# A change to a kernel

A Trainium2 kernel in raw Bass. Each change is traced through the code before it is run; then its result is given, and at the end why.

## The inputs

The reference program's inputs, by name, type and shape:

~~~text
L0_attn_X: float32 [1, 1024, 256]
L0_attn_Wq: float32 [256, 256]
L0_attn_Wk: float32 [256, 64]
L0_attn_Wv: float32 [256, 64]
L0_attn_Wo: float32 [256, 256]
L0_ffn_gate_weight: float32 [16, 256]
L0_ffn_expert_bias: float32 [16]
L0_ffn_gate_proj: float32 [16, 128, 256]
L0_ffn_up_proj: float32 [16, 128, 256]
L0_ffn_down_proj: float32 [16, 256, 128]
L0_ffn_shared_gate: float32 [128, 256]
L0_ffn_shared_up: float32 [128, 256]
L0_ffn_shared_down: float32 [256, 128]
L0_c: float32 [1, 256]
L0_wmod: float32 [256, 1536]
L1_attn_Wq: bfloat16 [4, 256, 256]
L1_attn_bq: bfloat16 [4, 256]
L1_attn_Wk: bfloat16 [4, 256, 256]
L1_attn_bk: bfloat16 [4, 256]
L1_attn_Wv: bfloat16 [4, 256, 256]
L1_attn_bv: bfloat16 [4, 256]
L1_attn_Wo: bfloat16 [4, 256, 256]
L1_attn_bo: bfloat16 [4, 256]
L1_ffn_gate_w: float32 [64, 256]
L1_ffn_gate_bias: float32 [64]
L1_ffn_w1: float32 [64, 64, 256]
L1_ffn_w2: float32 [64, 256, 64]
L1_ffn_shared_up: float32 [256, 256]
L1_ffn_shared_down: float32 [256, 256]
L1_c: float32 [1, 256]
L1_wmod: float32 [256, 1536]
~~~

## The kernel

This version passes the check below. Parts that the changes do not touch are left out, as marked.

~~~python
import concourse.bass as bass
from concourse import mybir
from concourse.alu_op_type import AluOpType as ALU
from contextlib import ExitStack
import itertools
import numpy as np
F32 = mybir.dt.float32
F32R = mybir.dt.float32r
BF16 = mybir.dt.bfloat16
I32 = mybir.dt.int32
ACT = mybir.ActivationFunctionType
AX = mybir.AxisListType
P = 128
T = 1024
D = 256
NJ = T // P
NC = D // P
HALF = 512
NH = T // HALF
BANKS = 8
EPS = 1e-5
HEADS, KV_HEADS, DH = 32, 8, 8
GQ = HEADS // KV_HEADS
QUAD = 32
M_HI, M_LO = 3 * DH, 3 * DH + 1
# ... lines 26 to 31 left out
class Order:
    def __init__(self, eng, sem):
        self.eng, self.sem, self.done, self.peak = eng, sem, 0, 0
    def mark(self, ins):
        ins.then_inc(self.sem, 1)
        self.done = self.done + 1
        return ins
    def settle(self):
        self.eng.wait_ge(self.sem, self.done)
# ... lines 41 to 43 left out
class Chip:
    def __init__(self, nc, ctx):
        self.nc, self.ctx = nc, ctx
        self.ps = ctx.enter_context(nc.psum_tensor("ps", [P, BANKS, HALF], F32))
        self.xT = self.sb("xT", [P, NC, T])
        self.h_hi = self.sb("h_hi", [P, NC, T], F32R)
        self.h_lo = self.sb("h_lo", [P, NC, T], F32R)
        self.ident = self.sb("ident", [P, P])
        self.mods = [self.sb(f"mod{i}", [P, 12]) for i in range(2)]
        self.part_sems = [self.sem("ln_" + s) for s in
# ... lines 54 to 58 left out
    def sem(self, name):
        return self.ctx.enter_context(self.nc.semaphore(name))
# ... lines 61 to 68 left out
class Modulation:
    loaded = False
    def __init__(self, nc, chip, ctx, layer, c_cols, wmod):
        n = f"mo{layer}_"
        self.nc, self.chip, self.mod, self.c_cols, self.wmod = nc, chip, chip.mods[layer], c_cols, wmod
# ... lines 74 to 77 left out
        self.raw = chip.sb(n + "raw", [P, 6 * NC], ctx=ctx)
        self.w_in, self.c_done, self.act_done, self.mm_done, self.kept, self.ready, self.order_sem = (
            chip.sem(n + s) for s in ("w_in", "c_in", "act", "mm", "kept", "ready", "ord"))
# ... lines 81 to 96 left out
    def keep(self, act, bank):
        act.wait_ge(self.mm_done, 1)
        self.nc.scalar.activation(self.raw[:], self.chip.ps[:, bank, 0:6 * NC], ACT.Copy).then_inc(self.kept, 1)
    def columns(self, dve, source, done):
        nc, tmp = self.nc, self.tmp
        order = Order(dve, self.order_sem)
# ... lines 103 to 115 left out
def first_load(nc, chip, x, ident, others, att):
    with ExitStack() as ctx:
        xt = chip.sb("x_tok", [P, NJ, D], ctx=ctx)
        x_in = [chip.sem(f"fl_x{i}") for i in range(NH)]
        id_in, turned = (chip.sem("fl_" + s) for s in ("id", "turned"))
# ... lines 121 to 152 left out
    def __init__(self, chip, ctx, name, xn=None, hf=None, pair=None):
# ... lines 154 to 170 left out
class NormPart:
    STATS, INVERT = 9, 2 + 3 * RSQRT_STEPS
    def __init__(self, nc, chip, tiles, layer, shift, scale, half, token_banks, back_banks, inverts=1):
        self.nc, self.chip, self.layer, self.shift, self.scale, self.half = nc, chip, layer, shift, scale, half
# ... lines 175 to 183 left out
        (self.tok_ready, self.rstd_ready, self.xn_act, self.xn_dve, self.back_ready,
         self.hi_ready, self.hf_ready, self.lo_ready, self.order_sem) = chip.part_sems
    def order(self, dve):
        order = Order(dve, self.order_sem)
# ... lines 188 to 234 left out
    def scale_dve(self, dve):
        for j in (2, 3):
            self.nc.vector.tensor_scalar(self.xn[:, j, :], self.tokens(j), self.mv[:, j, 0:1], self.rstd[:, j:j + 1],
                                         ALU.subtract, ALU.mult).then_inc(self.xn_dve, 1)
# ... lines 239 to 247 left out
    def finish_act(self, act):
        chip, nc = self.chip, self.nc
# ... lines 250 to 256 left out
        for c in range(NC):
            if c:
                act.wait_ge(self.hf_ready, self.k + 1)
            nc.scalar.activation(chip.h_hi[:, c, self.columns()], self.hf[:, c, :], ACT.Copy).then_inc(self.hi_ready, 1)
    def finish_scale(self, dve):
        chip, nc = self.chip, self.nc
# ... lines 263 to 268 left out
    def finish_low(self, dve):
        chip, nc = self.chip, self.nc
        for c in range(NC):
# ... lines 272 to 274 left out
            nc.vector.tensor_tensor(chip.h_lo[:, c, self.columns()], self.hf[:, c, :],
                                    chip.h_hi[:, c, self.columns()].bitcast(F32), ALU.subtract)\
                .then_inc(self.lo_ready, 1)
    def done(self, eng):
        eng.wait_ge(self.lo_ready, NC * self.k + NC)
# ... lines 280 to 314 left out
def three_parts(pe_out, nc, w_hi, w_lo, m_hi, m_lo, chunks, opens=True, closes=True):
    n = 3 * len(chunks)
    i = 0
    for k in chunks:
        for w, m in ((w_hi, m_hi), (w_hi, m_lo), (w_lo, m_hi)):
            last = nc.tensor.matmul(pe_out, w(k), m(k), start=(opens and i == 0), stop=(closes and i == n - 1))
            i += 1
    return last
class Attention0Weights:
    loaded = True
    def __init__(self, nc, chip, ctx, wq, wk, wv, output, rep_q, rep_k, lanes):
        self.nc = nc
        self.sources = (wq, 0, D), (wk, D, D + 64), (wv, D + 64, D + 128)
        self.constants = rep_q, rep_k, lanes
        self.raw = chip.sb("ap_w", [P, NC, D + 2 * 64], ctx=ctx)
        self.wd = [chip.sb(f"ap_wd{i}", [P, NC, 5, 2, 64], F32R, ctx) for i in range(2)]
        self.wv = [chip.sb(f"ap_wv{i}", [P, NC, 64], F32R, ctx) for i in range(2)]
        self.rk = output.out[:, 0:4, :].rearrange("p j (g n) -> p (j g) n", n=P)
        self.rk_r = chip.sb("ap_rk_r", [P, KV_HEADS, P], F32R, ctx)
        self.rq = chip.sb("ap_rq", [P, 2, P], ctx=ctx)
        self.lane = chip.sb("ap_lane", [P, 2], ctx=ctx)
        self.w_in, self.c_in, self.w_split, self.r_ready, self.v_zeroed, self.order_sem = (
            chip.sem("ap_" + s) for s in ("w", "c", "split", "r", "vz", "sord"))
    def load(self, sp):
        rep_q, rep_k, lanes = self.constants
        for w, a, b in self.sources:
            sp.dma_start(self.raw[:, :, a:b], w.rearrange("(k p) n -> p k n", p=P)).then_inc(self.w_in, 16)
# ... lines 342 to 344 left out
    def split(self, pool, repq_r, id_r, ident):
        nc, order = self.nc, Order(pool, self.order_sem)
        pool.wait_ge(self.w_in, 48)
        wide = [self.raw[:, k, 0:5 * 64].rearrange("p (t n) -> p t n", t=5).unsqueeze(2).to_broadcast([P, 5, 2, 64])
                for k in range(NC)]
        v = self.raw[:, :, 5 * 64:6 * 64]
        for k in range(NC):
            order.mark(nc.gpsimd.tensor_copy(self.wd[0][:, k], wide[k]))
        order.link(nc.gpsimd.tensor_copy(self.wv[0][:], v))
        for k in range(NC):
            order.mark(nc.gpsimd.tensor_tensor(self.wd[1][:, k], wide[k], self.wd[0][:, k].bitcast(F32),
                                               ALU.subtract))
        order.settle()
        nc.gpsimd.tensor_tensor(self.wv[1][:], v, self.wv[0][:].bitcast(F32), ALU.subtract)\
# ... lines 359 to 365 left out
class Attention0:
    loaded = True
    KREPS = 4
    def __init__(self, nc, chip, ctx, wq, wk, wv, output, rep_q, rep_k, lanes):
        self.nc, self.chip, self.output = nc, chip, output
        self.qT = chip.sb("a_qT", [P, 5, T], F32R, ctx)
        self.krep = chip.sb("a_krep", [P, self.KREPS, T], F32R, ctx)
        self.vall = chip.sb("a_vall", [P, KV_HEADS, NJ, QUAD], ctx=ctx)
        self.repq_r = chip.sb("a_repq_r", [P, 2, P], F32R, ctx)
        self.id_r = chip.sb("a_id_r", [P, P], F32R, ctx)
        self.kk = [chip.sb(f"a_kk{i}", [P, GQ, T], F32R, ctx) for i in range(2)]
        self.zeroed, self.kk_done = (chip.sem("a_" + s) for s in ("zeroed", "kk_done"))
        self.weights = Attention0Weights(nc, chip, ctx, wq, wk, wv, output, rep_q, rep_k, lanes)
    def clear_some(self, dve):
        self.nc.vector.memset(self.kk[0][:].bitcast(mybir.dt.uint32), 0).then_inc(self.zeroed, 1)
    def clear_rest(self, pool):
        self.nc.gpsimd.memset(self.vall[:], 0.0).then_inc(self.weights.v_zeroed, 1)
        self.nc.gpsimd.memset(self.kk[1][:].bitcast(mybir.dt.uint32), 0).then_inc(self.zeroed, 1)
        pool.wait_ge(self.weights.v_zeroed, 1)
        self.nc.gpsimd.memset(self.vall[:, :, :, DH:DH + 1], 1.0).then_inc(self.zeroed, 1)
    def load(self, sp):
        self.weights.load(sp)
        self.output.load(sp)
    def split(self, pool):
        self.weights.split(pool, self.repq_r, self.id_r, self.chip.ident)
        self.output.split(pool, self.nc.gpsimd)
# ... lines 392 to 398 stand in the diff
    SCALE = float(DH) ** -0.5
    BLOCKS, BLOCKS_Q = GQ * NJ, GQ * NH
    SCORE_BANKS, MAX_BANKS, MAX_SIZE, PVB = (0, 2), (4, 6), (2, 1), 7
    QA_STEP, QB_STEP, TURN_STEP = 3, 6, 4
    TURN_LAST, OUT_TURN, OUT_PRODUCTS = 3, 4, 6
    ao = att.output
    with ExitStack() as ctx:
        qT, krep, vall, repq_r, id_r, out, kk = att.qT, att.krep, att.vall, att.repq_r, att.id_r, att.output.out, att.kk
        weights = att.weights
        wd, wvp, rk_r, lane = weights.wd, weights.wv, weights.rk_r, weights.lane
        hi = chip.sb("ap_hi", [P, 2, HALF], F32R, ctx)
        qa = chip.sb("ac_qa", [P, 2, HALF], F32R, ctx)
        qb = chip.sb("ac_qb", [P, 2, HALF], F32R, ctx)
        probs = chip.sb("ac_p", [P, SLOTS, GQ, HALF], ctx=ctx)
        ot = chip.sb("ac_ot", [P, 2, HALF], ctx=ctx)
        part = chip.sb("ac_mxp", [P, 2, BLOCKS], ctx=ctx)
# ... lines 415 to 423 stand in the diff
            return u // NH, u % NH
        def head_of(pair, tile):
            return pair + 2 * tile
# ... lines 427 to 434 stand in the diff
        def s_take(key):
# ... lines 436 to 451 stand in the diff
                s_take(("rep", AT_KEYS[i]))
            if i in AT_JOB:
                s_take(("job", AT_JOB[i]))
        s_take(("qb", 0))
        for u in range(UNITS):
            for kt in range(STEPS):
                if kt == REP_STEP and u % NH == 0 and KREPS <= u // NH + 3 < KV_HEADS:
                    s_take(("rep", u // NH + 3))
                if kt == QA_STEP and u + 2 < UNITS:
                    s_take(("qa", u + 2))
                if kt == QB_STEP and u + 1 < UNITS:
                    s_take(("qb", u + 1))
                for pair in range(2):
                    s_take((u, kt, pair))
        m_place = {}
        def m_until(blocks):
            taken = []
            done = m_until.blocks
            while done < min(blocks, UNITS * BLOCKS):
                n = len(m_place)
                size = min(MAX_SIZE[n % 2], BLOCKS - done % BLOCKS)
                m_place[done] = n, size
                taken.append(done)
                done += size
# ... lines 476 to 488 stand in the diff
        def maxima_of(u):
# ... lines 490 to 495 stand in the diff
                n, slot, before, job = s_place[key]
                if before:
                    pe.wait_ge(score_free, before)
                if job:
                    pe.wait_ge(job_done, job)
                return SCORE_BANKS[slot]
            def m_bank(key):
                n, _ = m_place[key]
# ... lines 504 to 524 stand in the diff
                for j in range(NJ):
                    last = nc.tensor.transpose(ps[:, bank, j * width:(j + 1) * width],
                                               vT[:, j // 4, (j % 4) * P:(j % 4 + 1) * P],
                                               chip.ident[0:width, 0:width])
                last.then_inc(score_full, 1)
            def keys(g):
                bank = s_bank(("rep", g))
                if g == 0:
                    pe.wait_ge(weights.r_ready, 1)
                    pe.wait_ge(job_done, NH)
                for half in range(NH):
                    last = nc.tensor.matmul(ps[:, bank + half, :], rk_r[:, g, :],
                                            qT[:, 4, half * HALF:(half + 1) * HALF], start=True, stop=True)
# ... lines 538 to 544 stand in the diff
            def spread_q_max(u):
                g, qh = group_of(u)
                bank = s_bank(("qb", u))
                pe.wait_ge(m_ready, u + 1)
                nc.tensor.matmul(ps[:, bank, :], repq_r[:, g % 2, :], qT[:, g // 2, qh * HALF:(qh + 1) * HALF],
                                 start=True, stop=False)
                for q in range(4):
                    last = nc.tensor.matmul(ps[:, bank, q * P:(q + 1) * P], m4[:, u % 2, q, :], id_r[:],
                                            start=False, stop=(q == 3))
                last.then_inc(score_full, 1)
            def max_blocks(x):
                bank = m_bank(x)
                for i in range(m_place[x][1]):
                    u, p = divmod(x + i, BLOCKS)
                    g, qh = group_of(u)
                    j, pair, half, tile = p // BLOCKS_Q, p // (2 * NH) % 2, p // 2 % NH, p % 2
                    h, rows = head_of(pair, tile), tile_rows(tile)
                    if p == 0:
                        pe.wait_ge(score_free, s_place["qa", u][0] + 1)
                    if qh == 0 and j == 0 and half == 0:
                        pe.wait_ge(att.kk_done, g * GQ + 2 * pair + tile + 1)
                    last = nc.tensor.matmul(ps[:, bank + i, :], qa[rows, u % 2, j * P:(j + 1) * P],
                                            kk[g % 2][rows, h, half * HALF:(half + 1) * HALF], start=True, stop=True)
                last.then_inc(max_full, 1)
            def scores(u, kt, pair, first):
                bank = s_bank((u, kt, pair))
                if kt == 0 and pair == 0:
                    pe.wait_ge(score_free, s_place["qb", u][0] + 1)
                for tile in (first, 1 - first):
# ... lines 574 to 577 left out
                last.then_inc(score_full, 1)
            def values(step):
                if step < 0:
                    return
                u, kt = divmod(step, STEPS)
                pe.wait_ge(score_free, exps_done(u, kt))
                if kt == 0 and u:
                    pe.wait_ge(o_out, u)
                for h in range(GQ):
                    last = nc.tensor.matmul(ps[h * QUAD:(h + 1) * QUAD, PVB, :], vall[:, group_of(u)[0], kt, :],
                                            probs[:, step % SLOTS, h, :], start=(kt == 0), stop=(kt == STEPS - 1),
                                            skip_group_check=True)
                last.then_inc(pv_mm, 1)
            def turn(u):
                pe.wait_ge(o_out, u + 1)
                bank = m_bank(("turn", u))
                for q in range(4):
                    last = nc.tensor.transpose(ps[:, bank, q * P:(q + 1) * P], ot[:, u % 2, q * P:(q + 1) * P],
# ... lines 596 to 617 stand in the diff
                for kt in range(STEPS):
                    if kt == turn_step(u) and u:
                        turn(u - 1)
                    if kt == REP_STEP and ("rep", u // NH + 3) in s_place and u % NH == 0 and u // NH + 3 >= KREPS:
                        keys(u // NH + 3)
                    if kt == QA_STEP and u + 2 < UNITS:
                        spread_q(u + 2)
                    if kt == QB_STEP and u + 1 < UNITS:
                        spread_q_max(u + 1)
                    blocks = step_blocks[u, kt]
                    tile = 1
                    for x in blocks[0:1]:
                        max_blocks(x)
                        tile = (x + m_place[x][1] - 1) % 2
                    scores(u, kt, 0, 1 - tile)
                    for x in blocks[1:2]:
# ... lines 634 to 638 left out
                    if u == UNITS - 1 and kt == OUT_TURN:
                        pe.wait_ge(max_free, m_place["turn", u - 1][0] + 1)
# ... lines 641 to 643 left out
                    values(u * STEPS + kt - LAG)
            ao.done(pe, 0)
            norm.turn_in(pe)
            for step in range(UNITS * STEPS - LAG, UNITS * STEPS):
                values(step)
            turn(UNITS - 1)
        @block.scalar
        def _(act):
            def keep_q(dst, kind, u):
                n, slot, _, _ = s_place[kind, u]
                act.wait_ge(score_full, n + 1)
                nc.scalar.activation(dst[:, u % 2, :], ps[:, SCORE_BANKS[slot], :], ACT.Copy).then_inc(score_free, 1)
            def values_out(u):
                act.wait_ge(pv_mm, (u + 1) * STEPS)
                if u >= 2:
                    act.wait_ge(max_full, m_place["turn", u - 2][0] + 1)
                nc.scalar.activation(ot[:, u % 2, :], ps[:, PVB, :], ACT.Copy).then_inc(o_out, 1)
            def keep_hi(k):
# ... lines 662 to 669 stand in the diff
                if g >= KREPS:
                    act.wait_ge(att.kk_done, (g - KREPS + 1) * GQ)
                bank = SCORE_BANKS[slot]
                nc.scalar.activation(krep[:, g % KREPS, :].rearrange("p (h n) -> p h n", h=NH), ps[:, bank:bank + NH, :],
                                     ACT.Identity, bias=lane[:, 1:2]).then_inc(score_free, 1)
            def keep_v():
                n, slot, _, _ = s_place["v", 0]
                act.wait_ge(score_full, n + 1)
                bank = SCORE_BANKS[slot]
                nc.scalar.activation(vT, ps[0:KV_HEADS * DH, bank:bank + NH, :], ACT.Copy).then_inc(score_free, 1)
            def keep_v_turned():
                n, slot, _, _ = s_place["v turned", 0]
                act.wait_ge(score_full, n + 1)
                nc.scalar.activation(vall[:, :, :, 0:DH].rearrange("p g j d -> p j g d"),
# ... lines 684 to 694 stand in the diff
                    keep_v()
                if i == AT_V_TURNED:
# ... lines 697 to 704 stand in the diff
                    step = u * STEPS + kt
                    if kt == REP_STEP and ("rep", u // NH + 3) in s_place and u % NH == 0 and u // NH + 3 >= KREPS:
                        keep_keys(u // NH + 3)
                    if kt == QA_STEP and u + 2 < UNITS:
                        keep_q(qa, "qa", u + 2)
                    if kt == QB_STEP and u + 1 < UNITS:
                        keep_q(qb, "qb", u + 1)
                    if step >= SLOTS:
                        act.wait_ge(pv_mm, step - SLOTS + 1)
                    for pair in range(2):
                        n, slot, _, _ = s_place[u, kt, pair]
                        bank = SCORE_BANKS[slot]
                        act.wait_ge(score_full, n + 1)
                        nc.scalar.activation(probs[:, step % SLOTS, pair::2, :], ps[:, bank:bank + 2, :], ACT.Exp,
                                             scale=SCALE).then_inc(score_free, 1)
                    if kt == LAG - 1 and u:
# ... lines 721 to 723 left out
        def _(dve):
            order = Order(dve, order_sem)
            def join(k):
                t, half = JOBS[k]
                dve.wait_ge(score_free, s_place["job", k][0] + 1)
                nc.vector.scalar_tensor_tensor(qT[:, t, half * HALF:(half + 1) * HALF],
                                               hi[:, k % 2, :].bitcast(F32), lane[:, 0:1],
                                               ps[:, SCORE_BANKS[s_place["job", k][1]], :],
                                               ALU.mult, ALU.add).then_inc(job_done, 1)
            def find_max(x):
                u, p = divmod(x, BLOCKS)
# ... lines 735 to 737 left out
                dve.wait_ge(max_full, n + 1)
                nc.vector.tensor_reduce(flat[:, p:p + size], ps[:, bank:bank + size, :], AX.X, ALU.max)\
                    .then_inc(max_free, 1)
                if p + size == BLOCKS:
                    split_max(u, n + 1)
            def split_max(u, found):
                dve.wait_ge(max_free, found)
# ... lines 745 to 747 left out
                if u >= 2:
                    dve.wait_ge(score_full, s_place["qb", u - 2][0] + 1)
                by_pair = m4q[:, u % 2].rearrange("p q (t h) r -> p q h t r", t=2)
                negated = nm[:, u % 2].rearrange("p j (h t) -> p j h t", t=2)
                hi = by_pair[:, :, :, :, M_HI]
                order.link(nc.vector.tensor_copy(hi, negated))
                nc.vector.tensor_tensor(by_pair[:, :, :, :, M_LO], negated, hi.bitcast(F32), ALU.subtract)\
                    .then_inc(m_ready, 1)
            def outputs(u):
                g, qh = group_of(u)
                n, _ = m_place["turn", u]
                dve.wait_ge(max_full, n + 1)
                turned = ps[:, MAX_BANKS[n % 2], :].rearrange("p (q h r) -> p q h r", q=4, h=GQ)
                order.link(nc.vector.reciprocal(rinv[:, u % 2], turned[:, :, :, DH]))
                cols = out[:, qh * 4:(qh + 1) * 4, g * (GQ * DH):(g + 1) * (GQ * DH)]
                nc.vector.tensor_tensor(cols.rearrange("p q (h d) -> p q h d", h=GQ), turned[:, :, :, 0:DH],
                                        rinv[:, u % 2].unsqueeze(3).to_broadcast([P, 4, GQ, DH]), ALU.mult)\
# ... lines 765 to 776 stand in the diff
                        outputs(u - 1)
                    for x in step_blocks[u, kt]:
                        find_max(x)
            ao.keep_hi(dve, nc.vector.tensor_copy, 0, T_BANKS)
            ao.keep_lo(dve, 0, T_BANKS)
            ao.residual(dve, 0, M_BANKS)
            norm.stats(dve)
# ... lines 784 to 792 stand in the diff
                for h in (0, 2, 1, 3):
                    rows = slice(h * QUAD, (h + 1) * QUAD)
                    nc.gpsimd.tensor_copy(kk[g % 2][rows, h, :], krep[rows, g % KREPS, :]).then_inc(att.kk_done, 1)
class Attention0Output:
    def __init__(self, nc, chip, ctx, wo):
        self.nc, self.chip, self.wo = nc, chip, wo
        self.out = chip.sb("a_out", [P, NJ, D], ctx=ctx)
        self.w_hi, self.w_lo = (chip.sb("ao_w" + s, [P, NC, D], F32R, ctx)[:] for s in "hl")
        self.hf = chip.sb("ao_hf", [P, NC, HALF], ctx=ctx)
        self.w_raw = self.hf[:, 0, :].rearrange("p (k n) -> p k n", k=NC)
        self.w_in, self.w_split, self.turned, self.hi_done, self.lo_done, self.mm, self.added, self.order_sem = (
            chip.sem("ao_" + s) for s in ("wi", "ws", "turned", "hi", "lo", "mm", "add", "ord"))
    def load(self, sp):
        sp.dma_start(self.w_raw, self.wo.rearrange("(k p) n -> p k n", p=P)).then_inc(self.w_in, 16)
    def split(self, eng, ops):
        order = Order(eng, self.order_sem)
        eng.wait_ge(self.w_in, 16)
        order.link(ops.tensor_copy(self.w_hi, self.w_raw))
        ops.tensor_tensor(self.w_lo, self.w_raw, self.w_hi.bitcast(F32), ALU.subtract).then_inc(self.w_split, 1)
    def columns(self, half):
        return slice(half * HALF, (half + 1) * HALF)
# ... lines 814 to 819 left out
    def keep_hi(self, eng, copy, half, banks):
        for c in range(NC):
            eng.wait_ge(self.turned, half * NC + c + 1)
            copy(self.chip.h_hi[:, c, self.columns(half)], self.chip.ps[:, banks[c], :]).then_inc(self.hi_done, 1)
    def keep_lo(self, dve, half, banks):
        for c in range(NC):
            dve.wait_ge(self.hi_done, half * NC + c + 1)
            self.nc.vector.tensor_tensor(self.chip.h_lo[:, c, self.columns(half)], self.chip.ps[:, banks[c], :],
                                         self.chip.h_hi[:, c, self.columns(half)].bitcast(F32), ALU.subtract)\
                .then_inc(self.lo_done, 1)
    def product(self, pe, half, c, banks):
        cols = self.columns(half)
        pe.wait_ge(self.w_split, 1)
        pe.wait_ge(self.lo_done, (half + 1) * NC)
        three_parts(self.chip.ps[:, banks[c], :], self.nc,
                    lambda k: self.w_hi[:, k, c * P:(c + 1) * P], lambda k: self.w_lo[:, k, c * P:(c + 1) * P],
                    lambda k: self.chip.h_hi[:, k, cols], lambda k: self.chip.h_lo[:, k, cols],
                    range(NC)).then_inc(self.mm, 1)
    def residual(self, dve, half, banks):
        for c in range(NC):
            cols = self.columns(half)
            dve.wait_ge(self.mm, half * NC + c + 1)
            self.nc.vector.scalar_tensor_tensor(self.chip.xT[:, c, cols], self.chip.ps[:, banks[c], :],
                                                mod_col(self.chip, 0, 2, c), self.chip.xT[:, c, cols],
                                                ALU.mult, ALU.add).then_inc(self.added, 1)
    def done(self, eng, half):
        eng.wait_ge(self.added, (half + 1) * NC)
def attention0_output(nc, chip, ao, parts, beside, exp, T_BANKS, M_BANKS):
    with nc.Block() as block:
# ... lines 849 to 876 left out
        def _(act):
            ao.keep_hi(act, lambda dst, src: nc.scalar.activation(dst, src, ACT.Copy), 1, T_BANKS)
# ... lines 879 to 881 left out
class Router:
    loaded = False
    BANK = 6
    def __init__(self, nc, chip, ctx, tag, gate_w, gate_b, tri, n_experts, n_groups, top_groups, top_k, scaling):
        self.nc, self.chip, self.sources, E, G = nc, chip, (gate_w, gate_b, tri), n_experts, n_groups
# ... lines 887 to 890 left out
        self.raw, self.hi, self.lo = sb("w", [P, NC, E]), sb("wh", [P, NC, E], F32R), sb("wl", [P, NC, E], F32R)
        self.bias, self.tri = sb("b", [P, E]), sb("tri", [P, G, G])
        (self.w_in, self.b_in, self.w_split, self.split_order, self.logit_mm, self.sig_done, self.score_turned,
         self.bias_added, self.kept, self.cw_ready, self.turned, self.ready, self.order_sem) = (
            chip.sem(n + s) for s in ("w", "b", "ws", "so", "lg", "sg", "st", "ba", "kp", "cwr", "tu", "rdy", "ord"))
        self.name = n
    def extend(self, ctx):
        chip, E, G = self.chip, self.E, self.G
# ... lines 899 to 909 left out
    def load(self, sp):
        gate_w, gate_b, tri = self.sources
        E, G = self.E, self.G
        sp.dma_start(self.raw[:], gate_w.rearrange("(k p) n -> p k n", p=P)).then_inc(self.w_in, 16)
        sp.dma_start(self.bias[:], gate_b.rearrange("(a e) -> a e", a=1).to_broadcast([P, E])).then_inc(self.b_in, 16)
        sp.dma_start(self.tri[:], tri[:, 0:G, 0:G]).then_inc(self.b_in, 16)
    def split(self, pool):
        order = Order(pool, self.split_order)
        pool.wait_ge(self.w_in, 16)
        order.link(self.nc.gpsimd.tensor_copy(self.hi[:], self.raw[:]))
        self.nc.gpsimd.tensor_tensor(self.lo[:], self.raw[:], self.hi[:].bitcast(F32), ALU.subtract)\
            .then_inc(self.w_split, 1)
    def logits(self, pe, half):
        chip, E = self.chip, self.E
        pe.wait_ge(self.w_split, 1)
        cols = slice(half * HALF, (half + 1) * HALF)
        three_parts(chip.ps[0:E, self.BANK + half, :], self.nc,
# ... lines 927 to 953 left out
    def choose(self, dve, between):
# ... lines 955 to 960 left out
        order = Order(dve, self.order_sem)
# ... lines 962 to 971 left out
        for lv in range(1, len(top)):
            hi, lo = top[lv - 1][0], top[lv - 1][1]
# ... lines 974 to 1027 left out
        for half in range(NH):
# ... lines 1029 to 1031 left out
class Experts:
    loaded = False
    RAWS, CWS = 2, 4
    def __init__(self, nc, chip, ctx, tag, source, gated, n_plain, n_experts, slots, lag, looped, early, turn_after,
                 tail_ups, tail_downs, hold=None):
        self.nc, self.chip, self.source, self.gated = nc, chip, source, gated
# ... lines 1038 to 1048 left out
        self.raw = [chip.sb(f"{n}raw{i}", [P, self.wall], ctx=ctx) for i in range(self.RAWS)]
# ... lines 1050 to 1054 left out
        self.zero = chip.sb(n + "zero", [P, 1], ctx=ctx)
        self.w_in = [chip.sem(f"{n}win{i}") for i in range(self.RAWS)]
        self.w_split, self.down_mm, self.order_sem = (chip.sem(n + s) for s in ("ws", "dm", "po"))
# ... lines 1058 to 1061 left out
    def up_index(self, e, half):
        NP, first = self.n_plain, self.n_units - self.tail_ups
# ... lines 1064 to 1068 left out
    def down_index(self, d, half):
        NP, first = self.n_plain, self.n_units - self.tail_downs
# ... lines 1071 to 1081 left out
    def load_unit(self, sp, e, i, pos):
        slot, _ = self.place(i, pos, self.RAWS)
        if pos >= self.RAWS:
            sp.wait_ge(self.w_split, e - (self.RAWS - 1))
        sp.dma_start(self.raw[slot][:], self.source[e]).then_inc(self.w_in[slot], 16)
    def split_unit(self, pool, order, e, i, pos):
        nc = self.nc
        raw_slot, round_ = self.place(i, pos, self.RAWS)
        slot, _ = self.place(i, pos, self.slots)
        raw, w_hi, w_lo = self.raw[raw_slot], self.w_hi[slot], self.w_lo[slot]
# ... lines 1092 to 1098 left out
        nc.gpsimd.tensor_tensor(w_lo[:], raw[:], w_hi[:].bitcast(F32), ALU.subtract).then_inc(self.w_split, 1)
# ... lines 1100 to 1105 left out
    def split(self, pool):
        order = Order(pool, self.order_sem)
# ... lines 1108 to 1110 left out
def experts(nc, chip, tag, exp, layer, router, begun, next_parts, beside=(), mod=None, out=None, a=None):
    NP, LAG, S, PRE, STATIC, CWS = exp.n_plain, exp.lag, exp.slots, exp.ahead, exp.static, exp.CWS
# ... lines 1113 to 1117 left out
    with ExitStack() as ctx:
# ... lines 1119 to 1128 left out
        first_mm, up_mm, a_done, t_done, hf_done, hh_done, hl_done, cw_out, added = (
            chip.sem(n + s) for s in ("fm", "um", "a", "t", "hf", "hh", "hl", "cwo", "add"))
        cw_in = [chip.sem(f"{n}cwi{i}") for i in range(CWS)]
        if out is not None:
            turned, kept, kept_dve, stored = (chip.sem("s_" + s) for s in ("turned", "kept", "kd", "stored"))
            dst = out.rearrange("a (j p) d -> p (a j) d", p=P)
        block = ctx.enter_context(nc.Block())
        def load_weights(sp, c, i, pos):
            slot, _ = exp.place(i, pos, CWS, NP)
            if pos - NP >= CWS:
                sp.wait_ge(hf_done, c * 2 - (2 * (NP + CWS) - 2))
            if gated:
                sp.dma_start(cwb[:, slot].rearrange("p h n -> p (h n)"), cw_dram[c - NP].unsqueeze(0).to_broadcast([P, T]))\
                    .then_inc(cw_in[slot], 32)
            else:
                for k in range(2):
                    sp.dma_start(cwb[k * 64:(k + 1) * 64, slot].rearrange("p h n -> p (h n)"),
                                 cw_dram[c * 2 + (k - 2 * NP)].unsqueeze(0).to_broadcast([64, T])).then_inc(cw_in[slot], 16)
# ... lines 1147 to 1160 left out
        def _(sp):
            for e in range(exp.early + exp.RAWS, PRE + 1):
                exp.load_unit(sp, e, 0, e)
            for half in range(NH):
                cols = slice(half * HALF, (half + 1) * HALF)
                sp.wait_ge(router.ready, half + 1)
                sp.dma_start(cw_dram[:, cols], router.cwT[:, cols]).then_inc(cw_out, 16)
# ... lines 1168 to 1192 left out
        def low_part(eng, op, v, ring, source, hl_free):
            eng.wait_ge(hh_done, v + 1)
            if hl_free:
                eng.wait_ge(down_mm, v - (RINGS - 1))
            op(hl[:, ring, :], source, hh[:, ring, :].bitcast(F32), ALU.subtract).then_inc(hl_done, 1)
        @block.gpsimd
        def _(pool):
            order = Order(pool, exp.order_sem)
# ... lines 1201 to 1215 left out
        def _(pe):
            def up_of(e, slot, half, u, parity, waits):
                cols = slice(half * HALF, (half + 1) * HALF)
# ... lines 1219 to 1231 left out
            def down_of(slot, half, v, ring, first=False, last=False):
# ... lines 1233 to 1240 left out
                for c in range(NC):
                    mm = product(c, w_hi, hl, False, last)
                mm.then_inc(down_mm, 1)
# ... lines 1244 to 1288 left out
            if TU:
                first, second = n_units - 2, n_units - 1
# ... lines 1291 to 1318 left out
        def _(act):
            def up_values(u, slot, half, parity, a_waits, t_waits, t_free):
# ... lines 1321 to 1326 left out
                if not gated:
# ... lines 1328 to 1330 left out
                    nc.scalar.activation(t[:, slot, half, :], a[:, parity, :], ACT.Square).then_inc(t_done, 1)
# ... lines 1332 to 1334 left out
            def high_part(v, ring, source, wait_on, count, hh_free):
# ... lines 1336 to 1338 left out
                nc.scalar.activation(hh[:, ring, :], source, ACT.Copy).then_inc(hh_done, 1)
# ... lines 1340 to 1391 left out
            if TU:
                first, second = n_units - 2, n_units - 1
# ... lines 1394 to 1405 left out
            else:
# ... lines 1407 to 1412 left out
                for half, i in ((0, 0), (0, 1), (1, 1)):
                    act.wait_ge(turned, half * 2 + i + 1)
                    nc.scalar.activation(*out_tile(half, i), ACT.Copy).then_inc(kept, 1)
        @block.vector
        def _(dve):
            def gate(u, slot, half, parity, t_waits, t_free):
# ... lines 1419 to 1438 left out
            def low(d, half):
                v = exp.down_index(d, half)
                low_part(dve, nc.vector.tensor_tensor, v, v % RINGS, hf[:, v % RINGS, :], v >= RINGS)
# ... lines 1442 to 1452 left out
            def residual(half):
                d, cols = exp.down_index(n_units - 1, half), slice(half * HALF, (half + 1) * HALF)
# ... lines 1455 to 1487 left out
            if TU:
                first, second = n_units - 2, n_units - 1
# ... lines 1490 to 1529 left out
class Attention1Weights:
    loaded = False
    SCALE = float(D) ** -0.5
    def __init__(self, nc, chip, ctx, matrices, biases):
        self.nc, self.matrices, self.biases = nc, matrices, biases
        self.raw = chip.sb("b_wraw", [P, 4, NC, D], BF16, ctx)
        self.b_raw = chip.sb("b_braw", [P, 4, LAYERS, NC], BF16, ctx)
        self.w = chip.sb("b_w", [P, 2, NC, D], F32R, ctx)
        self.w_in, self.vo_in, self.b_in, self.w_ready = (chip.sem("b_" + s) for s in ("win", "voin", "bin", "wok"))
# ... lines 1539 to 1551 left out
    def split(self, pool):
        pool.wait_ge(self.w_in, 32)
        self.nc.gpsimd.tensor_copy(self.w[:, 1], self.raw[:, 1]).then_inc(self.w_ready, 1)
        self.nc.gpsimd.tensor_scalar(self.w[:, 0], self.raw[:, 0], self.SCALE, None, ALU.mult).then_inc(self.w_ready, 1)
def attention1(nc, chip, weights, before, after, router, exp, qk):
    ps = chip.ps
# ... lines 1558 to 1560 left out
    T_BANK, O_BANK = 4, 6
    FOLD_STEP = 4
    FIRST, SECOND = 0, 2
    SLOTS = 3
    with ExitStack() as ctx:
# ... lines 1566 to 1584 left out
        (bv_ready, vo_mm, vo_hi_done, vo_lo_done, b_ready, pj_mm, pj_hi, pj_lo, v_mm, v_his, v_los, s_mm, s_max, s_exp,
         s_norm, t_mm, t_hi, t_lo, o_mm, o_hi, o_lo, osem) = (
            chip.sem("b_" + s) for s in names)
# ... lines 1588 to 1613 left out
        def _(pe):
# ... lines 1615 to 1645 left out
            def layer(i, last_layer):
# ... lines 1647 to 1670 left out
                def values(half, c, first=0, last=NJ):
# ... lines 1672 to 1680 left out
                    mm = three_parts(ps[:, O_BANK + c, :], nc,
                                     lambda k: v_hi[:, k, cc], lambda k: v_lo[:, k, cc],
                                     lambda k: pt_hi[:, k, halfcols(half)], lambda k: pt_lo[:, k, halfcols(half)],
                                     chunks, opens=(first == 0), closes=(last == NJ))
                    if last == NJ:
                        mm.then_inc(o_mm, 1)
# ... lines 1687 to 1736 left out
        def _(act):
            def take_weights(m, scale, sem):
                nc.scalar.activation(w[:, m], w_raw[:, m], ACT.Copy, scale=scale).then_inc(sem, 1)
# ... lines 1740 to 1748 left out
            def keep_v(half, i):
                for bank in range(2):
                    act.wait_ge(v_mm, i * VB + (half * 2 + bank + 1))
                    j = half * 4 + bank * 2
                    nc.scalar.activation(v_hi[:, j:j + 2, :], ps[:, T_BANK + bank, :].rearrange("p (j d) -> p j d", j=2),
                                         ACT.Copy).then_inc(v_his, 1)
            def layer(i, last_layer):
# ... lines 1756 to 1762 left out
                def keep_turned(j):
                    act.wait_ge(t_mm, i * NJ + (j + 1))
                    nc.scalar.activation(pt_hi[:, :, j * P:(j + 1) * P],
                                         ps[:, T_BANK:T_BANK + 2, :].rearrange("p b (k q) -> p (b k) q", q=P),
                                         ACT.Copy).then_inc(t_hi, 1)
# ... lines 1768 to 1813 left out
        def _(dve):
            order = Order(dve, osem)
            MARKS = NJ
            def low(dst, psum, bias, hi, sem):
                nc.vector.scalar_tensor_tensor(dst, psum, bias, hi.bitcast(F32), ALU.add, ALU.subtract)\
                    .then_inc(sem, 1)
# ... lines 1820 to 1824 left out
            def keep_v(half, i):
                for bank in range(2):
                    dve.wait_ge(v_his, i * VB + (half * 2 + bank + 1))
                    j = half * 4 + bank * 2
                    nc.vector.tensor_tensor(v_lo[:, j:j + 2, :], ps[:, T_BANK + bank, :].rearrange("p (j d) -> p j d", j=2),
                                            v_hi[:, j:j + 2, :].bitcast(F32), ALU.subtract).then_inc(v_los, 1)
            def low_fold(i, bank):
                dve.wait_ge(vo_hi_done, i + 1)
                nc.vector.tensor_tensor(vo_lo[:].rearrange("p k n -> p (k n)"), ps[:, bank, :],
                                        vo_hi[:].rearrange("p k n -> p (k n)").bitcast(F32), ALU.subtract)                    .then_inc(vo_lo_done, 1)
# ... lines 1835 to 1844 left out
            def layer(i, last_layer):
# ... lines 1846 to 1860 left out
                def low_turned(j):
                    dve.wait_ge(t_hi, i * NJ + (j + 1))
                    cols = slice(j * P, (j + 1) * P)
                    nc.vector.tensor_tensor(pt_lo[:, :, cols],
                                            ps[:, T_BANK:T_BANK + 2, :].rearrange("p b (k q) -> p (b k) q", q=P),
                                            pt_hi[:, :, cols].bitcast(F32), ALU.subtract).then_inc(t_lo, 1)
# ... lines 1867 to 1938 left out
def two_adaln_layers_kernel(nc: bass.Bass, x, c0, wmod0, wq0, wk0, wv0, wo0, router0, router_bias0, experts0,
                            c1, wmod1, wq1, bq1, wk1, bk1, wv1, bv1, wo1, bo1, router1, router_bias1, experts1,
                            ident, rep_q, rep_k, lanes, tri, out):
    with ExitStack() as ctx:
        chip = Chip(nc, ctx)
        with ExitStack() as stage:
# ... lines 1945 to 1947 left out
            with ExitStack() as inner:
                att = Attention0(nc, chip, inner, wq0, wk0, wv0, output, rep_q, rep_k, lanes)
# ... lines 1950 to 1997 left out
def gated_weights(gate, up, down, s_gate, s_up, s_down):
    def first(a, s):
        a = np.concatenate([s[None], a])
        return a.transpose(0, 2, 1).reshape(len(a), NC, P, P).transpose(0, 2, 1, 3).reshape(len(a), P, NC * P)
    last = np.concatenate([s_down[None], down]).transpose(0, 2, 1)
# ... lines 2003 to 2009 left out
def kernel(**inputs):
# ... lines 2011 to 2013 left out
    cols = lambda v: v.reshape(NC, P).T
# ... lines 2015 to 2036 left out
~~~

## The check

Each version is built for the chip and then run in the instruction-level simulator with its race detector on. The run must end, and the outputs must be finite and agree with the reference within bounds. A version can fail by a data race, a semaphore race, a deadlock, NaN or inf, wrong values, a read of memory that it has not written, or a refusal by the build. The simulator fills memory that was never written with NaN and refuses most reads of bytes that still belong to an earlier tile.

## Change 1, to the kernel above

~~~diff
--- before.py
+++ after.py
@@ -392,7 +392,7 @@
 def attention0_heads(nc, chip, att, norm, T_BANKS, M_BANKS):
     ps = chip.ps
     UNITS, STEPS = KV_HEADS * NH, NJ
-    LEAD = 10
+    LEAD_FIRST, LEAD = 3, 10
     KREPS = att.KREPS
     REP_STEP = 1
     SLOTS, LAG = 4, 2
@@ -415,9 +415,11 @@
         nm = chip.sb("ac_nm", [P, 2, 4, GQ], ctx=ctx)
         m4 = chip.sb("ac_m4", [P, 2, 4, P], F32R, ctx)
         rinv = chip.sb("ac_ri", [P, 2, 4, GQ], ctx=ctx)
-        (score_full, score_free, max_full, max_free, m_ready, pv_mm, o_out, zeroed, job_done, order_sem) = (
-            chip.sem("ac_" + s) for s in ("sful", "sfre", "mful", "mfre", "mrdy", "pv", "out", "zero", "job", "ord"))
+        (score_full, score_free, max_full, max_free, m_ready, pv_mm, o_out, zeroed, job_done, job_low, order_sem) = (
+            chip.sem("ac_" + s) for s in ("sful", "sfre", "mful", "mfre", "mrdy", "pv", "out", "zero", "job", "jlow", "ord"))
         vT = probs[0:KV_HEADS * DH, SLOTS - 1, 0:2, :]
+        def raw(k):
+            return probs[D // 4:P, 0, k % 2, :]
         m4q = m4[:].rearrange("p u q (h r) -> p u q h r", h=GQ)
         block = ctx.enter_context(nc.Block())
         def group_of(u):
@@ -427,8 +429,10 @@
         def tile_rows(tile):
             return slice(tile * 2 * QUAD, (tile + 1) * 2 * QUAD)
         JOBS = [(t, half) for t in (4, 0, 1, 2, 3) for half in range(NH)]
-        AT_Q, AT_V, AT_V_TURNED = 0, 2, 6
-        AT_KEYS, AT_JOB = {4: 1, 12: 2, 18: 3}, {8: 4, 10: 5, 14: 6, 16: 7, 20: 8, 22: 9}
+        FIRST_JOBS = 2 * NH
+        AT_Q, AT_V, AT_V_TURNED = 1, 0, 5
+        AT_KEYS = {4: 1, 20: 2, 21: 3}
+        AT_JOB = {7: 4, 9: 5, 11: 6, 13: 7, 15: 8, 17: 9}
         s_place = {}
         s_last = [0, 0]
         s_job = [0, 0]
@@ -436,16 +440,15 @@
             n = len(s_place)
             s_place[key] = n, n % 2, s_last[n % 2], s_job[n % 2]
             s_last[n % 2] = n + 1
-            s_job[n % 2] = key[1] + 1 if key[0] == "job" else 0
-        for k in range(2 * NH):
+            s_job[n % 2] = key[1] + 1 if key[0] == "job" and key[1] < FIRST_JOBS else 0
+        for k in range(FIRST_JOBS):
             s_take(("job", k))
         s_take(("rep", 0))
         s_take(("qa", 0))
-        for i in range(max(AT_JOB) + 1):
+        s_take(("v", 0))
+        for i in range(max(AT_KEYS) + 1):
             if i == AT_Q:
                 s_take(("qa", 1))
-            if i == AT_V:
-                s_take(("v", 0))
             if i == AT_V_TURNED:
                 s_take(("v turned", 0))
             if i in AT_KEYS:
@@ -476,13 +479,14 @@
             m_until.blocks = done
             return taken
         m_until.blocks = 0
-        lead_blocks = m_until(BLOCKS + LEAD)
+        lead_blocks = m_until(BLOCKS + LEAD_FIRST)
         step_blocks = {}
         for u in range(UNITS):
             for kt in range(STEPS):
                 if kt == TURN_STEP and u:
                     m_place["turn", u - 1] = len(m_place), 1
-                step_blocks[u, kt] = m_until(BLOCKS + LEAD + GQ * (u * STEPS + kt + 1))
+                lead = LEAD if u else LEAD_FIRST + (LEAD - LEAD_FIRST) * (kt + 1) // STEPS
+                step_blocks[u, kt] = m_until(BLOCKS + lead + GQ * (u * STEPS + kt + 1))
         m_place["turn", UNITS - 1] = len(m_place), 1
         def turn_step(u):
             return TURN_LAST if u == UNITS - 1 else TURN_STEP
@@ -490,6 +494,11 @@
             return max(n for x, (n, _) in m_place.items() if isinstance(x, int) and x // BLOCKS == u) + 1
         def exps_done(u, kt):
             return s_place[u, kt, 1][0] + 1
+        def job_of(eng, k):
+            if k < FIRST_JOBS:
+                eng.wait_ge(job_done, k + 1)
+            else:
+                eng.wait_ge(job_low, k - FIRST_JOBS + 1)
         @block.tensor
         def _(pe):
             def s_bank(key):
@@ -504,21 +513,24 @@
                 if n >= 2:
                     pe.wait_ge(max_free, n - 1)
                 return MAX_BANKS[n % 2]
-            def job(k):
+            def job(k, first=0, last=NC):
                 t, half = JOBS[k]
                 cols = slice(half * HALF, (half + 1) * HALF)
-                three_parts(ps[:, s_bank(("job", k)), :], nc,
-                            lambda k: wd[0][:, k, t, :, :], lambda k: wd[1][:, k, t, :, :],
-                            lambda k: chip.h_hi[:, k, cols], lambda k: chip.h_lo[:, k, cols],
-                            range(NC)).then_inc(score_full, 1)
-            def values_weights():
-                bank = s_bank(("v", 0))
-                for half in range(NH):
-                    cols = slice(half * HALF, (half + 1) * HALF)
-                    last = three_parts(ps[0:KV_HEADS * DH, bank + half, :], nc,
-                                       lambda k: wvp[0][:, k, :], lambda k: wvp[1][:, k, :],
-                                       lambda k: chip.h_hi[:, k, cols], lambda k: chip.h_lo[:, k, cols], range(NC))
-                last.then_inc(score_full, 1)
+                bank = s_bank(("job", k)) if first == 0 else SCORE_BANKS[s_place["job", k][1]]
+                mm = three_parts(ps[:, bank, :], nc,
+                                 lambda k: wd[0][:, k, t, :, :], lambda k: wd[1][:, k, t, :, :],
+                                 lambda k: chip.h_hi[:, k, cols], lambda k: chip.h_lo[:, k, cols],
+                                 range(first, last), opens=(first == 0), closes=(last == NC))
+                if last == NC:
+                    mm.then_inc(score_full, 1)
+            def values_weights(half):
+                bank = SCORE_BANKS[s_place["v", 0][1]] if half else s_bank(("v", 0))
+                cols = slice(half * HALF, (half + 1) * HALF)
+                last = three_parts(ps[0:KV_HEADS * DH, bank + half, :], nc,
+                                   lambda k: wvp[0][:, k, :], lambda k: wvp[1][:, k, :],
+                                   lambda k: chip.h_hi[:, k, cols], lambda k: chip.h_lo[:, k, cols], range(NC))
+                if half:
+                    last.then_inc(score_full, 1)
             def values_turned():
                 bank, width = s_bank(("v turned", 0)), KV_HEADS * DH
                 pe.wait_ge(score_free, s_place["v", 0][0] + 1)
@@ -538,7 +550,7 @@
                 last.then_inc(score_full, 1)
             def spread_q(u):
                 g, qh = group_of(u)
-                pe.wait_ge(job_done, NH + (g // 2) * NH + qh + 1)
+                job_of(pe, NH + (g // 2) * NH + qh)
                 nc.tensor.matmul(ps[:, s_bank(("qa", u)), :], repq_r[:, g % 2, :],
                                  qT[:, g // 2, qh * HALF:(qh + 1) * HALF], start=True, stop=True)\
                     .then_inc(score_full, 1)
@@ -596,22 +608,25 @@
                                                chip.ident[:])
                 last.then_inc(max_full, 1)
             pe.wait_ge(weights.w_split, 1)
-            for k in range(2 * NH):
+            for k in range(FIRST_JOBS):
                 job(k)
             keys(0)
             spread_q(0)
+            values_weights(0)
             for i, x in enumerate(lead_blocks):
                 max_blocks(x)
+                if i == AT_V:
+                    values_weights(1)
                 if i == AT_Q:
                     spread_q(1)
-                if i == AT_V:
-                    values_weights()
                 if i == AT_V_TURNED:
                     values_turned()
                 if i in AT_KEYS:
                     keys(AT_KEYS[i])
                 if i in AT_JOB:
-                    job(AT_JOB[i])
+                    job(AT_JOB[i], 0, 1)
+                if i - 1 in AT_JOB:
+                    job(AT_JOB[i - 1], 1, NC)
             pe.wait_ge(zeroed, 1)
             spread_q_max(0)
             for u in range(UNITS):
@@ -662,8 +677,16 @@
                 n, slot, _, _ = s_place["job", k]
                 act.wait_ge(score_full, n + 1)
                 if k >= 2:
-                    act.wait_ge(job_done, k - 1)
-                nc.scalar.activation(hi[:, k % 2, :], ps[:, SCORE_BANKS[slot], :], ACT.Copy).then_inc(score_free, 1)
+                    job_of(act, k - 2)
+                bank = SCORE_BANKS[slot]
+                if k < FIRST_JOBS:
+                    nc.scalar.activation(hi[:, k % 2, :], ps[:, bank, :], ACT.Copy).then_inc(score_free, 1)
+                    return
+                t, half = JOBS[k]
+                cols = slice(half * HALF, (half + 1) * HALF)
+                nc.scalar.activation(hi[D // 4:P, k % 2, :], ps[D // 4:P, bank, :], ACT.Copy)
+                nc.scalar.activation(raw(k), ps[D // 4:P, bank, :], ACT.Copy)
+                nc.scalar.activation(qT[0:D // 4, t, cols], ps[0:D // 4, bank, :], ACT.Copy).then_inc(score_free, 1)
             def keep_keys(g):
                 n, slot, _, _ = s_place["rep", g]
                 act.wait_ge(score_full, n + 1)
@@ -684,11 +707,11 @@
                                      ps[:, SCORE_BANKS[slot], :].rearrange("p (j g d) -> p j g d", j=NJ, g=KV_HEADS),
                                      ACT.Copy).then_inc(score_free, 1)
             chip.warm_up(ACT.Exp)
-            for k in range(2 * NH):
+            for k in range(FIRST_JOBS):
                 keep_hi(k)
             keep_keys(0)
             keep_q(qa, "qa", 0)
-            for i in range(max(AT_JOB) + 1):
+            for i in range(max(AT_KEYS) + 1):
                 if i == AT_Q:
                     keep_q(qa, "qa", 1)
                 if i == AT_V:
@@ -697,8 +720,9 @@
                     keep_v_turned()
                 if i in AT_KEYS:
                     keep_keys(AT_KEYS[i])
-                if i in AT_JOB:
-                    keep_hi(AT_JOB[i])
+                if i - 1 in AT_JOB:
+                    keep_hi(AT_JOB[i - 1])
+            job_of(act, len(JOBS) - 1)
             keep_q(qb, "qb", 0)
             for u in range(UNITS):
                 for kt in range(STEPS):
@@ -765,12 +789,10 @@
                     .then_inc(max_free, 1)
             nc.vector.memset(m4[:].bitcast(mybir.dt.uint32), 0).then_inc(zeroed, 1)
             dve.wait_ge(zeroed, 1)
-            for k in range(2 * NH):
+            for k in range(FIRST_JOBS):
                 join(k)
-            for i, x in enumerate(lead_blocks):
+            for x in lead_blocks:
                 find_max(x)
-                if i in AT_JOB:
-                    join(AT_JOB[i])
             for u in range(UNITS):
                 for kt in range(STEPS):
                     if kt == turn_step(u) and u:
@@ -784,9 +806,19 @@
             outputs(UNITS - 1)
         @block.gpsimd
         def _(pool):
+            def low(k):
+                t, half = JOBS[k]
+                pool.wait_ge(score_free, s_place["job", k][0] + 1)
+                nc.gpsimd.tensor_tensor(qT[D // 4:P, t, half * HALF:(half + 1) * HALF], raw(k),
+                                        hi[D // 4:P, k % 2, :].bitcast(F32), ALU.subtract).then_inc(job_low, 1)
             pool.wait_ge(att.zeroed, 3)
             for g in range(KV_HEADS):
                 pool.wait_ge(score_free, s_place["rep", g][0] + 1)
+                if g == 2:
+                    pool.wait_ge(att.kk_done, 2 * GQ)
+                    for k in range(FIRST_JOBS, len(JOBS)):
+                        low(k)
+                    job_of(pool, len(JOBS) - 1)
                 if g >= 2:
                     pool.wait_ge(max_free, maxima_of((g - 1) * NH - 1))
                     pool.wait_ge(score_free, exps_done((g - 1) * NH - 1, STEPS - 1))
~~~

### Trace

1. The diff in order.
- `LEAD_FIRST, LEAD = 3, 10`: a shorter lead.
- New semaphore `job_low`, and `raw(k)` = `probs[64:128, 0, k % 2, :]`.
- `FIRST_JOBS = 4`; new positions AT_Q 1, AT_V 0, AT_V_TURNED 5, AT_KEYS {4,20,21}, AT_JOB {7,...,17}.
- `s_take`: late jobs leave `s_job` at 0; "v" is taken before the loop.
- `lead_blocks` and `step_blocks` are sized anew.
- `job_of(eng, k)` waits on `job_done` or `job_low`.
- PE: `job` is split by chunk, `values_weights` is split by half, and `spread_q` waits through `job_of`.
- ACT: `keep_hi` writes hi, raw and the upper half of qT for late jobs, and a final `job_of(act, 9)` is added.
- DVE: late joins are removed.
- Pool: `low(k)` is added, with a block under `if g == 2`.

2. Numbering of the score slots. Jobs 0 to 3 take n 0 to 3, rep 0 takes n=4, qa 0 takes n=5, v takes n=6. In the loop: i=1 qa 1 n=7; i=4 rep 1 n=8; i=5 v turned n=9; jobs 4 to 9 at i=7,9,...,17 take n=10 to 15; i=20 rep 2 n=16; i=21 rep 3 n=17. Then qb 0 takes n=18. Slots alternate between banks 0-1 and banks 2-3.

3. Is the lead long enough for i up to 21? `m_until(35)` takes sizes 2,1,2,1,...; 20 places reach block 30, place 20 reaches 32, then 33 and 35. That gives 23 places, i=0 to 22. The largest key index, 21, and the second chunk of job 9 at i=18 both fall inside. This holds.

4. Does the PE order match the numbering? After job 3, PE runs keys(0), spread_q(0) and values_weights(0) (n=6), then at i=0 values_weights(1), which increments once. At i=1 comes spread_q(1) (n=7), at i=4 keys(1) (n=8), at i=5 the turned values (n=9). ACT takes qa 0, then `keep_v` at i=0, then qa 1 at i=1. The orders agree, and one increment per key keeps `score_full` equal to n+1.

5. Do the split accumulations keep their banks? Job 4 opens in bank 0 at i=7 after `score_free >= 9`, and closes at i=8. In between only `max_blocks` runs, in banks 4, 5 or 6. `opens=(first == 0)` gives start only on the first matmul, so the second chunk adds. The Trainium skill says a start clears the bits of its own bank only, so the group survives.

6. Are the new operands legal and written? ACT reads PSUM and writes SBUF. Pool reads `raw(k)` and `hi[64:128]`, both SBUF and both from partition 64, and writes `qT[64:128]`; it never touches PSUM. `vT` is `probs[0:64, 3, ...]`, disjoint from `raw`. Before Exp overwrites probs slot 0, ACT waits for `job_of(act, 9)`, that is `job_low >= 6`, so the raw reads are finished.

7. Do hi and raw reach Pool in order? Of the three activations only the last increments `score_free`. The Trainium skill describes ScalarE's queue as strict FIFO, with an engine-attached increment fired on completion. Nothing printed points to a later activation completing before an earlier one, so no fault is claimed here.

8. Can the ring of two hi/raw buffers advance? `keep_hi(k)` for k >= 2 runs `job_of(act, k - 2)`:
- k=4 (i=8): `job_done >= 3`, from DVE join 2.
- k=5 (i=10): `job_done >= 4`, from join 3.
- k=6 (i=12): 4 is not below FIRST_JOBS, so `job_low >= 1`.

The only increment of `job_low` is in Pool's `low(k)`; the first is `low(4)`. DVE no longer joins late jobs.

9. When does Pool reach `low(4)`? Its loop begins each trip with `pool.wait_ge(score_free, s_place["rep", g][0] + 1)`. Trip g=0 waits 5 and copies kk[0]. Trip g=1 waits 9 and copies kk[1]. Trip g=2 first waits `score_free >= 17`, because rep 2 has n=16. Only after that line comes the `if g == 2` block with the `kk_done` wait and `for k in range(FIRST_JOBS, len(JOBS)): low(k)`. All `low` calls stand behind 17.

10. Can `score_free` reach 17? Its increments are ACT's, one per key in n order. Before `keep_hi(6)` ACT has released n=0 to 11, so the value is 12. ACT then stands at `keep_hi(6)` on `job_low >= 1`. The fifth increment still needed is that of `keep_keys(2)` at i=20, later in the same ACT program. ACT needs `low(4)`; Pool needs `keep_keys(2)`. No other engine increments either semaphore, so the cycle closes on every schedule.

11. Could the inner wait in `low` have been the intended one? `low(4)` waits `score_free >= 11`, already met at 12. That does not help, since the outer wait at 17 precedes it in Pool's program order.

12. Does anything certain fail before this point? With n=10 and n=11 read by ACT, PE puts job 6 in slot 0 after `score_free >= 11`, and job 7 in slot 1 after 12. Job 8 needs 13 and stops PE at i=15. `kk_done` for g=0 and g=1 is complete, so PE's earlier blocks run. No race shows up to here.

13. Weighing: the unmarked activations in step 7 are at most a remote concern. The wait cycle of ACT on `job_low >= 1` and Pool on `score_free >= 17` is certain and involves only printed lines. The forecast is a deadlock, met at the third late job.

Verdict before the run: it deadlocks (chance of passing: 3 in 100).

### Result

The version deadlocked.

~~~text
DeadlockException: Deadlock detected!
simulate(): machine quiescent with 55 timeline(s) still parked — deadlock:
  core 0 I-3117: parked on SemWait { wait: SyncWait { sync_type: semaphore, id: 145, ant_name: Some("ac_jlow"), wait_mode: sem_ge_imm, wait_value: Some(1), wait_reg: None }, receive_overhead_ns: 8 }
  core 0 I-3939: parked on SemWait { wait: SyncWait { sync_type: semaphore, id: 138, ant_name: Some("ac_mful"), wait_mode: sem_ge_imm, wait_value: Some(17), wait_reg: None }, receive_overhead_ns: 7 }
[cut]
~~~

## Trying a fix

Steps 9 and 10 found this. I-3117's `ac_jlow` wait for 1 is `keep_hi(6)`; I-3939's `ac_mful` wait for 17 is DVE at place 16, starved by PE stopped at i=15. Pool's wait for 17 is likely in the cut part. The `low` calls must precede it.

~~~diff
--- before.py
+++ after.py
@@ -814,5 +814,4 @@
             pool.wait_ge(att.zeroed, 3)
             for g in range(KV_HEADS):
-                pool.wait_ge(score_free, s_place["rep", g][0] + 1)
                 if g == 2:
                     pool.wait_ge(att.kk_done, 2 * GQ)
@@ -820,4 +819,5 @@
                         low(k)
                     job_of(pool, len(JOBS) - 1)
+                pool.wait_ge(score_free, s_place["rep", g][0] + 1)
                 if g >= 2:
                     pool.wait_ge(max_free, maxima_of((g - 1) * NH - 1))
~~~

After trip 1, Pool waits only for `score_free` 11 to 16, each given by the matching `keep_hi`. `job_low` then rises to 6, ACT reaches `keep_keys(2)`, and its release meets 17. No count or space changes. The remaining risk is what the deadlock hid: the unmarked activations that write `hi` and `raw`, if the race detector wants an increment on each. In-order ScalarE completion weighs against that. Chance of passing: 88 in 100.

The patched version passed the check.

The run confirms that moving the rep wait behind the `low` block cures the cycle; the patched version was not run on a chip. It adds no wait and gives up no part of the change. The forecast's "Pool waits only for `score_free` 11 to 16" is too narrow: before `job_low` reaches 6, Pool also waits for `kk_done` 8, which its own trips 0 and 1 supply. The printed lines show no other place to mend.

## Why change 1 failed

The rule comes from the code: a queue runs its waits in program order, so work that another engine needs must not stand behind a wait which can be met only after that engine has had the work. The rep wait line also stands in the starting kernel. There DVE joined the late jobs, so ScalarE's progress up to `keep_keys(2)` did not depend on Pool's third trip. A chip would hang too (not run): the Trainium skill's page on debugging hangs names unsatisfiable semaphore waits as a cause.

The trace in hindsight. The forecast before the first run was right, and by the real cause. Steps 8 to 10 decided it, and they hold on a recount. What step 1 calls the upper half of `qT` is `qT[0:D // 4]`, partitions 0 to 63; `low` writes partitions 64 to 127.

The doubt in step 7, about the two unmarked activations before the one that raises `score_free`, stands unchanged in the patched version. The simulator accepted it there; that does not settle the chip.

To carry over. When work that another engine's buffer ring waits on moves to a new queue, list every wait ahead of it in that queue, and check that each threshold can be reached without the increments that the work behind it has yet to give.
